# A change to a kernel

A Trainium2 kernel in raw Bass. Each change is traced through the code before it is run; then its result is given, and at the end why.

## The inputs

From the reference program:

~~~python
kernel_name = 'mk_gnn_resnorm_d4_gnn_r8_f1b6bf'
~~~

The reference program's inputs, by name, type and shape:

~~~text
x: float32 [6250, 128]
src: int32 [100000]
dst: int32 [100000]
edge_attr_128: float32 [100000, 128]
L0_gnn_w1: float32 [128, 128]
L0_gnn_b1: float32 [128]
L0_gnn_we: float32 [128, 128]
L0_gnn_be: float32 [128]
L0_gnn_eps: float32 []
L0_gnn_gn_weight: float32 [128]
L0_gnn_gn_bias: float32 [128]
L0_gnn_gn_mean_scale: float32 [128]
L1_gnn_W_w: float32 [128, 128]
L1_gnn_W_b: float32 [128]
L1_gnn_a_w: float32 [256, 1]
L1_gnn_a_b: float32 [1]
L2_gnn_Wq: float32 [128, 128]
L2_gnn_bq: float32 [128]
L2_gnn_Wk: float32 [128, 128]
L2_gnn_bk: float32 [128]
L2_gnn_Wv: float32 [128, 128]
L2_gnn_bv: float32 [128]
L3_gnn_re_w1: float32 [384, 256]
L3_gnn_re_b1: float32 [256]
L3_gnn_re_w2: float32 [256, 128]
L3_gnn_re_b2: float32 [128]
L3_gnn_oe_w1: float32 [128, 256]
L3_gnn_oe_b1: float32 [256]
L3_gnn_oe_w2: float32 [256, 128]
L3_gnn_oe_b2: float32 [128]
L3_gnn_ea_w1: float32 [256, 256]
L3_gnn_ea_b1: float32 [256]
L3_gnn_ea_w2: float32 [256, 128]
L3_gnn_ea_b2: float32 [128]
~~~

## The kernel

This version passes the check below. Parts that the changes do not touch are left out, as marked.

~~~python
from contextlib import ExitStack
import numpy as np
import concourse.bass as bass
from concourse import mybir
from concourse.alu_op_type import AluOpType as ALU
F32 = mybir.dt.float32
BF16 = mybir.dt.bfloat16
I32 = mybir.dt.int32
ACT = mybir.ActivationFunctionType
AX = mybir.AxisListType
P = 128
N, E, D = 6250, 100000, 128
HID = 256
HEADS, HD = 8, 16
NT = 50
NP = NT * P
RT = (N + P - 1) // P
ET = (E + P - 1) // P
EP = ET * P
PAD_NODE = RT * P - 1
G = 4
# ... lines 22 to 32 stand in the diff
    taken = []
# ... lines 34 to 43 left out
def pipeline(eng, iters, per, *stages, lags=None, loads=0):
    lags = lags or range(len(stages))
    last = max(lags)
    begin = loads + per * max(0, -(-(last - loads) // per))
    rounds = (iters * per - begin) // per
    def fixed(turns):
        for t in turns:
            for stage, lag in zip(stages, lags):
                if 0 <= t - lag < iters * per:
                    stage(*divmod(t - lag, per))
    fixed(range(begin))
    with eng.Fori(0, rounds) as m:
        for t in range(begin, begin + per):
# ... lines 57 to 62 stand in the diff
        skip_runtime_bounds_check_because="the step table is clamped to this range when it is made")
    return vals
def phase_tables(nc, k, table0, table, agg):
    with ExitStack() as c:
        sb = lambda n, s, d: c.enter_context(nc.sbuf_tensor(n, s, d))
        sem = semaphores(nc, c, "t_")
# ... lines 69 to 83 left out
        ek = sb("t_ek", [P, 2, SB], I32)
# ... lines 85 to 92 left out
        hi_idx = sb("t_hi_idx", [P, ST], I32)
        loi = sb("t_loi", [P, SB, P], I32)
# ... lines 95 to 101 stand in the diff
        tabled, begun, table_stored = sem("tabled"), sem("begun"), sem("table_stored")
# ... lines 103 to 105 left out
        with nc.Block() as block:
            @block.sync
            def _(sp):
# ... lines 109 to 111 left out
                first = [(k.w["L0_gnn_w1t"][:], k.small["L0_gnn_w1t"]),
                         (k.X[:], k.small["x"].rearrange("(t p) d -> p t d", p=P)),
                         (k.b["L0_gnn_b1"][:], k.small["L0_gnn_b1"].to_broadcast([P, D])),
                         (k.b["L0_gnn_be"][:], k.small["L0_gnn_be"].to_broadcast([P, D])),
# ... lines 116 to 121 stand in the diff
                small += [(k.b[n][:], k.small[n].to_broadcast([P, k.small[n].shape[1]])) for n in ROWS_RESIDENT[2:]]
                small += [(k.kv_b[:, h * D:(h + 1) * D], k.small[n].to_broadcast([P, D]))
# ... lines 124 to 136 left out
                for n in range(2):
                    sp.dma_start(k.ek[n][0:1, :], k.ek_dram[n:n + 1, :]).then_inc(got, 16)
                for g, (at, n) in enumerate(quads):
                    sp.wait_ge(tabled, g + 1)
                    sp.dma_start(flat(table0, at, n), flat(table, at, n)).then_inc(table_stored, 16)
# ... lines 142 to 147 stand in the diff
            @block.gpsimd
            def _(g):
                g.iota(step_i[:], pattern=[[P, SB]], base=0, channel_multiplier=1).then_inc(const, 1)
                g.iota(k.lane_i[:], pattern=[[1, P]], base=0, channel_multiplier=0).then_inc(const, 1)
# ... lines 152 to 160 left out
            def _(v):
                n = [0]
                def link(ins):
                    n[0] += 1
                    ins.then_inc(chain, 1)
                    v.wait_ge(chain, n[0])
# ... lines 167 to 231 left out
                v.sem_inc(conv, 3)
                for j in range(SB):
                    v.wait_ge(turned, 2 * j + 2)
# ... lines 235 to 242 stand in the diff
                link(v.scalar_tensor_tensor(out=alive[:], in0=relf[:], scalar=float(P), in1=alive[:],
# ... lines 244 to 249 stand in the diff
            @block.scalar
            def _(a):
                a.wait_ge(spread, 1)
# ... lines 253 to 298 left out
def phase_linear(nc, k, name, X, W, cols, bias, OUT, tables=(), also=None, scale=1.0, parts=None, extra=(),
                 storing=None, after=None):
    with ExitStack() as c:
        sb = lambda n, s, d: c.enter_context(nc.sbuf_tensor(name + n, s, d))
        sem = semaphores(nc, c, name)
        tile = sb("_tile", [P, NG, 4, P], F32)
        tile_t = sb("_tile_t", [P, NG, 4, P], F32)
        staged, turned, copied, product, added, stored = (
            sem(n) for n in ("_staged", "_turned", "_copied", "_product", "_added", "_stored"))
# ... lines 308 to 320 left out
                def stage(i, j):
                    v.tensor_copy(tile[:, j, 0:SIZES[j], :], X[:, tiles(i, j), :]).then_inc(staged, 1)
# ... lines 323 to 403 left out
    def link(ins):
        n[0] += 1
        ins.then_inc(sem, 1)
        v.wait_ge(sem, n[0])
    return link
class Norm:
# ... lines 410 to 413 left out
        sb = lambda n, s: c.enter_context(nc.sbuf_tensor(name + n, s, F32))
        self.stats = sb("stats", [P, NT, 6])
        self.mean, self.half, self.root, self.shift = (sb(n, [P, NT]) for n in ("mean", "half", "root", "shift"))
        self.counted, self.ask, self.rooted, self.known, self.done, self.scaled = (
            sem(n) for n in ("counted", "ask", "rooted", "known", "done", "scaled"))
    def vector(self, link, v, Y, OUT):
        of_cut = lambda cut: (b[:, cut] for b in (self.mean, self.half, self.root, self.shift))
        for n, cut in enumerate(self.CUTS):
# ... lines 422 to 434 left out
        for n, cut in enumerate(self.CUTS):
# ... lines 436 to 443 left out
    def scalar(self, a, Y, OUT):
        for n, cut in enumerate(self.CUTS):
            a.wait_ge(self.ask, n + 1)
            self.nc.scalar.activation(self.half[:, cut], self.root[:, cut], ACT.Sqrt).then_inc(self.rooted, 1)
        for n, cut in enumerate(self.CUTS):
            a.wait_ge(self.known, n + 1)
            for t in range(cut.start + self.ON_VECTOR, cut.stop):
# ... lines 451 to 535 stand in the diff
                v.wait_ge(marked, 2)
                v.scalar_tensor_tensor(out=hi, in0=hi, scalar=1.0, in1=live, op0=ALU.add, op1=ALU.mult).then_inc(marked, 1)
                v.wait_ge(marked, 3)
# ... lines 539 to 574 stand in the diff
        sb = lambda n, s, d: c.enter_context(nc.sbuf_tensor("n0_" + n, s, d))
        sem = semaphores(nc, c, "n0_")
# ... lines 577 to 634 left out
                    pe.matmul(k.psum[:, n, 0:D], k.ones[:], total[:, n, :], start=True, stop=True).then_inc(have, 1)
# ... lines 636 to 642 stand in the diff
        @block.gpsimd
        def _(g):
            g.tensor_tensor(S2, Hs, a_w[1], ALU.mult).then_inc(multiplied, 1)
        @block.vector
# ... lines 647 to 660 stand in the diff
        at = [0]
# ... lines 662 to 667 left out
        count16 = c.enter_context(nc.sbuf_tensor("o_count16", [P, SB, NT], BF16))
# ... lines 669 to 672 left out
        node, nought = take([P, SB]), take([P, NT])
        table = take([P, SB], I32)
        chain, cast, summed, digits_known, stored, table_known, kept, got = (
            sem(n) for n in ("chain", "cast", "summed", "digits_known", "stored", "table_known", "kept", "got"))
        with nc.Block() as block:
# ... lines 678 to 713 left out
            def _(sp):
# ... lines 715 to 719 left out
                with nc.allow_non_contiguous_dma(reason="a column per block of steps"):
                    sp.dma_start(k.order_dram[0].rearrange("(j p) -> p j", p=P), table).then_inc(kept, 16)
                sp.wait_ge(kept, 16)
# ... lines 723 to 736 stand in the diff
        used += U * NT
        wide = room16[:, used:].bitcast(F32)
        away = wide[:, 0:U * P].rearrange("p (j e) -> p j e", j=PER)
        picked = wide[:, U * P:U * P + U * WIDE].rearrange("p (j q n) -> p j q n", j=PER, q=G8)
        placed = wide[:, U * (P + WIDE):U * (P + WIDE + NT)].rearrange("p (j q n) -> p j q n", j=PER, q=G8)
# ... lines 742 to 747 stand in the diff
        rel_used, lo_used, lo_ready, mask_ready, scored, placed_done, expanded, read, place_read, rows_ready, slot_free = (
            sem(n) for n in ("rel_used", "lo_used", "lo_ready", "mask_ready", "scored", "placed", "expanded", "read",
                             "place_read", "rows_ready", "slot_free"))
        chain, ready, preset, bias_in, sp_turn, pool_turn = (
            sem(n) for n in ("chain", "ready", "preset", "bias_in", "sp_turn", "pool_turn"))
# ... lines 753 to 756 left out
        with nc.Block() as block:
# ... lines 758 to 774 left out
            def _(pe):
# ... lines 776 to 780 left out
                        regs["node"] = load_steps(nc, pe, k.ek[1], i * U, RT - 1)
# ... lines 782 to 787 left out
                def score(i, j):
# ... lines 789 to 791 left out
# ... lines 792 to 800 stand in the diff
                def expand(i, j):
                    n = PER * i + j
# ... lines 803 to 813 stand in the diff
# ... lines 814 to 836 left out
            def _(v):
                link_no = [0]
                def link(ins):
                    link_no[0] += 1
                    ins.then_inc(preset, 1)
                    v.wait_ge(preset, link_no[0])
# ... lines 843 to 845 left out
# ... lines 846 to 853 stand in the diff
                    v.wait_ge(rel_in[j], 16 * i + 16)
                    v.wait_ge(rows_ready, 2 * (PER * i + j) + 2)
                    v.tensor_scalar(is_rel[:, j, :], rel[:, j, :], k.part[:, 0:1], None, ALU.is_equal).then_inc(rel_used, 1)
# ... lines 857 to 902 left out
            def _(g):
                with g.Fori(0, ITERS) as i:
                    for u in range(U):
# ... lines 906 to 908 left out
                        if u % G == 0:
# ... lines 910 to 917 stand in the diff
    with ExitStack() as c:
        sem = semaphores(nc, c, "x_")
# ... lines 920 to 948 left out
def phase_attend(nc, k, by_src, agg, room):
    SLOTS = 8
    TURNS = STEPS // (SLOTS * G)
    with ExitStack() as c:
        sem = semaphores(nc, c, "a_")
# ... lines 954 to 960 stand in the diff
# ... lines 961 to 1000 left out
                def one_hot(i, g):
                    v.wait_ge(group_in[g], 16 * i + 16)
                    v.wait_ge(product, SLOTS * i + g + 1)
                    v.tensor_tensor(oh[:, g], k.lane[:].unsqueeze(1).to_broadcast([P, G, P]),
                                    ring[:, g * G:(g + 1) * G, D + 1:D + 2].to_broadcast([P, G, P]),
                                    ALU.is_equal).then_inc(oh_ready, 1)
# ... lines 1007 to 1009 left out
                        regs["node"] = load_steps(nc, v, k.order, n * G, NT - 1)
# ... lines 1011 to 1020 left out
        sem = semaphores(nc, c, "b_")
# ... lines 1022 to 1032 left out
def phase_heads_edges(nc, k, table, Q3, agg, AW, room, before):
    with ExitStack() as c:
        sb = lambda n, s, d: c.enter_context(nc.sbuf_tensor("h_" + n, s, d))
        sem = semaphores(nc, c, "h_")
        idx = sb("idx", [P, U], I32)
        rows = room[:, 0:U * 2 * D].rearrange("p (u d) -> p u d", d=2 * D)
# ... lines 1039 to 1047 stand in the diff
        oht_ready, oh_ready, product, kq_ready, clipped, weighed, msg_ready, spread, added, zero, chain = (
            sem(n) for n in ("oht_ready", "oh_ready", "product", "kq_ready", "clipped", "weighed", "msg_ready", "spread",
# ... lines 1050 to 1052 left out
        with nc.Block() as block:
# ... lines 1054 to 1077 left out
                        regs["node"] = load_steps(nc, pe, k.ek[1], i * U, RT - 1)
# ... lines 1079 to 1105 left out
            def _(v):
# ... lines 1107 to 1111 left out
                v.sem_inc(msg_ready, GROUPS)
# ... lines 1113 to 1119 stand in the diff
                    v.wait_ge(rel_in[j], 16 * i + 16)
                    v.tensor_scalar(oht[:, j % 2, :], rel[:, j, :], k.part[:, 0:1], None, ALU.is_equal).then_inc(oht_ready, 1)
                def sum_matrix(i, j):
                    v.wait_ge(spread, GROUPS * i + j + 1)
# ... lines 1124 to 1151 left out
                            regs["node"] = load_steps(nc, v, k.ek[1], i * U, RT - 1)
# ... lines 1153 to 1163 left out
        sem = semaphores(nc, c, "g_")
# ... lines 1165 to 1182 left out
def phase_relation_edges(nc, k, table, D3, agg, before):
    with ExitStack() as c:
        sb = lambda n, s, d: c.enter_context(nc.sbuf_tensor("r_" + n, s, d))
        sem = semaphores(nc, c, "r_")
        room = k.X[:].rearrange("p t d -> p (t d)")
        rows = room[:, 0:U * HID].rearrange("p (u d) -> p u d", d=HID)
        msg = room[:, U * HID:U * HID + 2 * G * HID].rearrange("p (h q d) -> p h q d", h=2, d=HID)
# ... lines 1190 to 1196 stand in the diff
        row_in = k.row_in
        idx_ready, pool_turn, sp_turn = sem("idx_ready"), sem("pool_turn"), sem("sp_turn")
        oht_ready, oh_ready, product, summed, msg_ready, spread, added, zero = (
            sem(n) for n in ("oht_ready", "oh_ready", "product", "summed", "msg_ready", "spread", "added", "zero"))
# ... lines 1201 to 1203 left out
        with nc.Block() as block:
# ... lines 1205 to 1235 left out
                        regs["node"] = load_steps(nc, pe, k.ek[1], i * U, RT - 1)
# ... lines 1237 to 1264 left out
            def _(v):
# ... lines 1266 to 1268 left out
                v.sem_inc(summed, 2 * GROUPS)
# ... lines 1270 to 1276 stand in the diff
                    v.wait_ge(rel_in[j], 16 * i + 16)
                    v.tensor_scalar(oht[:, j % 2, :], rel[:, j, :], k.part[:, 0:1], None, ALU.is_equal).then_inc(oht_ready, 1)
# ... lines 1279 to 1297 left out
                def add_sums(q):
                    def add_one(i, j):
                        if j == 0 and q == 0:
                            regs["node"] = load_steps(nc, v, k.ek[1], i * U, RT - 1)
                        n = GROUPS * i + j
                        if q == 0:
                            v.wait_ge(spread, n + 3)
                        t = bass.ds(regs["node"][G * j + q], 1)
                        v.wait_ge(added, G * n + q + 2 * G)
                        v.tensor_tensor(agg[:, t, :], agg[:, t, :], sums(j, q).unsqueeze(1), ALU.add).then_inc(added, 1)
                    return add_one
# ... lines 1309 to 1312 left out
        sb = lambda n, s, d: c.enter_context(nc.sbuf_tensor("u_" + n, s, d))
        sem = semaphores(nc, c, "u_")
# ... lines 1315 to 1329 left out
        weighed, folded, fold_copied, deg_turned, row_made, staged, turned, copied, hidden, active, product, added = (
            sem(n) for n in ("weighed", "folded", "fold_copied", "deg_turned", "row_made", "staged", "turned", "copied",
                             "hidden", "active", "product", "added"))
# ... lines 1333 to 1400 left out
                def stage(i, j):
                    if not (isinstance(i, int) and i == 0):
                        v.wait_ge(x_in[1], 16)
                    v.tensor_copy(tile[j][:, 0, :].rearrange("p (t d) -> p t d", d=P), k.X[:, tiles(i, j), :])
                    for f in range(2):
                        ins = v.tensor_copy(tile[j][:, 1 + f, :].rearrange("p (t d) -> p t d", d=P),
                                            agg[:, tiles(i, j), f * P:(f + 1) * P])
                    ins.then_inc(staged, 1)
# ... lines 1409 to 1431 left out
        sem = semaphores(nc, c, "z_")
# ... lines 1433 to 1461 left out
def build(nc, ap, out):
    k = Kit()
    k.small = ap
    k.ea_t, k.src, k.dst = ap["ea_t"], ap["src"], ap["dst"]
    dram = lambda n, s, d: nc.dram_tensor(n, s, d, kind="Internal").ap()
# ... lines 1467 to 1471 left out
    k.lo_rows = dram("lo_rows", (ST, P), BF16)
    table0 = dram("table0", (NP, D), F32)
# ... lines 1474 to 1480 stand in the diff
        k.psum = c.enter_context(nc.psum_tensor("psum", [P, 8, 512], F32))
        k.lane_i, k.part_i = sb("lane_i", [P, P], I32), sb("part_i", [P, 1], I32)
        k.lane, k.part, k.minus_part = sb("lane", [P, P], F32), sb("part", [P, 1], F32), sb("minus_part", [P, 1], F32)
        k.ident, k.ones = sb("ident", [P, P], F32), sb("ones", [P, P], F32)
        k.earlier, k.ones16, k.worth = sb("earlier", [P, P], BF16), sb("ones16", [P, P], BF16), sb("worth", [P, P], BF16)
        k.worth_of, k.step_no = sb("worth_of", [P, 4], F32), sb("step_no", [P, SB], F32)
        k.hi_rows, k.count = sb("hi_rows", [P, SB, P], BF16), sb("count", [P, SB, ITERS], F32)
# ... lines 1488 to 1496 stand in the diff
        k.kv = sb("w_kv", [P, 2 * D], F32)
        k.b = {n: sb("b_" + n, [P, ap[n].shape[1]], F32) for n in ROWS_RESIDENT}
# ... lines 1499 to 1505 stand in the diff
        k.kv_stored, k.ps_stored = c.enter_context(nc.semaphore("kv_stored")), c.enter_context(nc.semaphore("ps_stored"))
        k.turn_free = c.enter_context(nc.semaphore("turn_free"))
        k.X = sb("X", [P, NT, D], F32)
        R1 = sb("R1", [P, NT, 256], F32)
        r1 = R1[:].rearrange("p t d -> p (t d)")
        half1 = lambda b: r1[:, b * NT * D:(b + 1) * NT * D].rearrange("p (t d) -> p t d", d=D)
        agg = half1(0)
        phase_tables(nc, k, tiled(table0), half1(1), agg)
# ... lines 1514 to 1532 stand in the diff
        stores = phase_linear(nc, k, "l2", k.X[:], k.kv[:], 2 * D, k.kv_b[:], R1[:], tables=[(None, None, tiled(table_kv))],
                              storing=k.kv_stored)
        phase_linear(nc, k, "l3", k.X[:], k.w["L2_gnn_Wq"][:], D, k.b["L2_gnn_bq"][:], upper,
# ... lines 1536 to 1563 stand in the diff
        arrays[name] = np.ascontiguousarray(inputs[name])
    for name in ROWS:
        arrays[name] = np.asarray(inputs[name]).reshape(1, -1)
# ... lines 1567 to 1570 left out
    arrays = layout(inputs)
# ... lines 1572 to 1578 left out
~~~

## The check

Each version is built for the chip and then run in the instruction-level simulator with its race detector on. The run must end, and the outputs must be finite and agree with the reference within bounds. A version can fail by a data race, a semaphore race, a deadlock, NaN or inf, wrong values, a read of memory that it has not written, or a refusal by the build. The simulator fills memory that was never written with NaN and refuses most reads of bytes that still belong to an earlier tile. The race detector takes semaphore waits and drains, with what follows from them, as order. Queue order serves between TensorE's matmuls and transposes, except in the row-tile case below; on another engine it does not order a compute instruction's write after an earlier compute instruction's read, whatever the distance. It also counts as data races, when nothing orders them, two engines on one PSUM bank and 32-partition quadrant, reads included; two matmuls from different row tiles of one tiling mode into one bank and quadrant; and two Pool instructions in which different Q7 cores both read or both write the same 16 partitions, the cores being counted from each operand's start partition. A wait on an engine's compute instruction covers its earlier compute instructions. Most reads of SBUF or PSUM bytes last written under another tensor's name are refused, padding included.

## Change 1, to the kernel above

~~~diff
--- before.py
+++ after.py
@@ -22,11 +22,14 @@
 GROUPS = 4
 U = G * GROUPS
 ITERS = 2 * -(-(ET + RT - 1) // (2 * U))
+RING = 64
+TILE_GROUPS = -(-ET // G)
+CYCLES = -(-ET // U)
+TILE_COLS = (CYCLES + 1) * U
 STEPS = ITERS * U
 SB = -(-(STEPS + U) // P)
 ST = SB * P
 ROW = D + 2
-FAR = float(2 ** 18)
 EPS = 1e-5
 NEG = -3.0e38
 def semaphores(nc, c, prefix):
@@ -57,6 +60,19 @@
             for stage, lag in zip(stages, lags):
                 stage(m + (t - lag) // per, (t - lag) % per)
     fixed(range(begin + rounds * per, iters * per + last))
+def staggered(eng, per, *stages, loads=0):
+    rounds = (min(lag + count for _, lag, count in stages) - loads) // per
+    def fixed(turns):
+        for t in turns:
+            for stage, lag, count in stages:
+                if 0 <= t - lag < count:
+                    stage(*divmod(t - lag, per))
+    fixed(range(loads))
+    with eng.Fori(0, rounds) as m:
+        for t in range(loads, loads + per):
+            for stage, lag, _ in stages:
+                stage(m + (t - lag) // per, (t - lag) % per)
+    fixed(range(loads + rounds * per, max(lag + count for _, lag, count in stages)))
 def load_steps(nc, eng, row, first, top, count=U):
     _, vals = nc.values_load_multi_w_load_instructions(
         row[0:1, bass.ds(first, count)], engines=[eng.engine], min_val=0, max_val=top,
@@ -95,7 +111,7 @@
         loaded, spread, rows, gathered = sem("loaded"), sem("spread"), sem("rows"), k.gathered
         weighted, edges_known, copied = sem("weighted"), sem("edges_known"), sem("copied")
         chain, stored, turned, const, got = sem("chain"), sem("stored"), sem("turned"), sem("const"), sem("got")
-        conv, tables = sem("conv"), sem("tables")
+        conv, tables, idx_in = sem("conv"), sem("tables"), sem("idx_in")
         tile_t = sb("t_tile_t", [P, 2, 4, P], F32)
         b1e = sb("t_b1e", [P, D], F32)
         x_in, x_turned, x_copied, x_product = sem("x_in"), sem("x_turned"), sem("x_copied"), sem("x_product")
@@ -116,6 +132,7 @@
                          (k.one_eps[:], k.small["L0_gnn_eps"].to_broadcast([P, 1]))]
                 for to, of in first:
                     sp.dma_start(to, of).then_inc(x_in, 16)
+                sp.dma_start(k.tile_idx, k.small["src_by_lane"]).then_inc(idx_in, 16)
                 small = [(k.w[n][:].rearrange("p (r d) -> p r d", d=k.small[n].shape[1]),
                           k.small[n].rearrange("(r p) d -> p r d", p=P)) for n in RESIDENT[1:]]
                 small += [(k.kv[:, 0:D], k.small["L2_gnn_Wk"]), (k.kv[:, D:2 * D], k.small["L2_gnn_Wv"])]
@@ -142,6 +159,7 @@
                 sp.wait_ge(conv, 3)
                 sp.dma_start(k.rel_rows.rearrange("(j p) e -> p j e", p=P), relh[:]).then_inc(stored, 16)
                 sp.dma_start(k.lo_rows.rearrange("(j p) e -> p j e", p=P), lof[:]).then_inc(stored, 16)
+                sp.wait_ge(idx_in, 16)
                 sp.wait_ge(stored, 64)
                 sp.wait_ge(got, 32)
                 sp.wait_ge(table_stored, 16 * len(quads))
@@ -235,8 +253,8 @@
                     link(v.tensor_copy(k.rel_cols[:, j * P:(j + 1) * P], k.psum[:, 2 * (j % 2), 0:P]))
                     link(v.tensor_copy(k.src_cols[:, j * P:(j + 1) * P], k.psum[:, 2 * (j % 2) + 1, 0:P]))
                     v.sem_inc(k.turn_free, 1)
-                link(v.tensor_copy(k.src_idx[:], k.src_cols))
-                link(v.tensor_scalar(hi_idx[:], k.src_idx[:], 7, None, ALU.arith_shift_right))
+                link(v.tensor_copy(hi_idx[:], k.src_cols[:]))
+                link(v.tensor_scalar(hi_idx[:], hi_idx[:], 7, None, ALU.arith_shift_right))
                 link(v.tensor_copy(k.hi_cols, hi_idx[:]))
                 link(v.tensor_scalar(srcg[:], srcg[:], 7, None, ALU.arith_shift_right))
                 link(v.tensor_scalar(alive[:], relf[:], 0.0, None, ALU.is_ge))
@@ -244,6 +262,8 @@
                                             op0=ALU.is_lt, op1=ALU.mult))
                 link(v.scalar_tensor_tensor(out=alive[:], in0=srcg[:], scalar=1.0, in1=alive[:], op0=ALU.add, op1=ALU.mult))
                 link(v.tensor_scalar(k.hi_rows[:], alive[:], -1.0, None, ALU.add))
+                v.wait_ge(got, 32)
+                link(v.tensor_scalar(k.slot[:], k.ek[0][:], RING - 1, None, ALU.bitwise_and))
                 v.wait_ge(weighted, 16 * (len(RESIDENT) + len(ROWS_RESIDENT) + 5))
                 link(v.tensor_scalar(k.b["L2_gnn_bq"][:], k.b["L2_gnn_bq"][:], HD ** -0.5, None, ALU.mult))
                 link(v.memset(k.none[:], 0.0))
@@ -451,85 +471,93 @@
                 ins = self.nc.scalar.activation(OUT[:, t, :], Y[:, t, :], ACT.Identity, bias=self.shift[:, t:t + 1],
                                                 scale=self.root[:, t:t + 1])
             ins.then_inc(self.scaled, 1)
-def phase_conv_edges(nc, k, table, agg, room, before, by_src):
+def phase_conv_edges(nc, k, table, agg, room, by_src):
     with ExitStack() as c:
         sb = lambda n, s, d: c.enter_context(nc.sbuf_tensor("c0_" + n, s, d))
         sem = semaphores(nc, c, "c0_")
-        idx = sb("idx", [P, U], I32)
-        ea = room[:, 0:U * P].rearrange("p (u e) -> p u e", e=P)
-        rows = room[:, U * P:U * (P + D)].rearrange("p (u d) -> p u d", d=D)
-        msg = sb("msg", [P, 2, G, D], F32)
+        idx = sb("idx", [P, 2, U], I32)
+        ring = room[:, 0:RING * D].rearrange("p (u d) -> p u d", d=D)
+        rows = room[:, RING * D:(RING + U) * D].rearrange("p (u d) -> p u d", d=D)
+        ea = room[:, (RING + U) * D:(RING + 2 * U) * D].rearrange("p (j e) -> p j e", e=G * P)
         oh = sb("oh", [P, 2, G, P], F32)
-        same_high = sb("same_high", [P, SB, P], BF16)
-        matched, counted, marked, fill_done = sem("matched"), sem("counted"), sem("marked"), sem("fill_done")
-        filled = by_src.rearrange("(t p) d -> p t d", p=P)
-        ea_in = [sem(f"ea_in{u}") for u in range(U)]
+        ea_in = [sem(f"ea_in{j}") for j in range(GROUPS)]
         row_in = k.row_in
         ea_free, row_free, idx_ready, pool_turn = sem("ea_free"), sem("row_free"), sem("idx_ready"), sem("pool_turn")
         product, summed, msg_ready, oh_ready, spread, added = (
             sem(n) for n in ("product", "summed", "msg_ready", "oh_ready", "spread", "added"))
+        same_high = sb("same_high", [P, SB, P], BF16)
+        matched, counted, marked, fill_done = sem("matched"), sem("counted"), sem("marked"), sem("fill_done")
+        filled = by_src[0:STEPS * P, :].rearrange("(t p) d -> p t d", p=P)
+        PER = RING // G
+        TURNS = PER // GROUPS
+        STEP_GROUPS = STEPS // G
+        of_ring = lambda j: ring[:, G * j:G * j + G, :]
         with nc.Block() as block:
             @block.sync
             def _(sp):
-                with sp.Fori(0, ITERS) as i:
-                    tile = load_steps(nc, sp, k.ek[0], i * U, ET - 1)
-                    for u in range(U):
-                        if u % G == 0:
-                            sp.wait_ge(ea_free, GROUPS * i + u // G + 1)
-                        sp.dma_start(ea[:, u, :], k.ea_t[:, bass.ds(tile[u] * P, P)]).then_inc(ea_in[u], 16)
+                def load(i, j):
+                    sp.wait_ge(ea_free, PER * i + j + 1)
+                    sp.dma_start(ea[:, j % GROUPS, :], k.ea_t[:, bass.ds((PER * i + j) * (G * P), G * P)]
+                                 ).then_inc(ea_in[j % GROUPS], 16)
+                staggered(sp, PER, (load, 0, TILE_GROUPS))
             @block.gpsimd
             def _(g):
-                with g.Fori(0, ITERS) as i:
-                    for u in range(U):
-                        if u % G == 0:
-                            g.wait_ge(idx_ready, GROUPS * i + u // G + 1)
-                            g.wait_ge(row_free, GROUPS * i + u // G + 1)
-                            g.sem_inc(pool_turn, 1)
+                def gather(i, j):
+                    if j % GROUPS == 0:
+                        g.wait_ge(idx_ready, TURNS * i + j // GROUPS + 1)
+                    g.wait_ge(row_free, PER * i + j + 1)
+                    g.sem_inc(pool_turn, 1)
+                    for q in range(G):
+                        u = G * (j % GROUPS) + q
                         g.indirect_dma_start(out=rows[:, u, :], out_offset=None, in_=table,
-                                             in_offset=bass.IndirectOffsetOnAxis(ap=idx[:, u:u + 1], axis=0)
+                                             in_offset=bass.IndirectOffsetOnAxis(ap=idx[:, j // GROUPS % 2, u:u + 1], axis=0)
                                              ).then_inc(row_in[u], 16)
+                staggered(g, PER, (gather, 0, TILE_GROUPS))
             @block.tensor
             def _(pe):
                 pe.sem_inc(ea_free, GROUPS)
                 pe.sem_inc(spread, 2)
+                regs = {}
                 def edge_product(i, j):
-                    pe.wait_ge(summed, GROUPS * i + j + 1)
+                    n = PER * i + j
+                    pe.wait_ge(summed, n + 1)
+                    pe.wait_ge(ea_in[j % GROUPS], 16 * (TURNS * i + j // GROUPS) + 16)
                     for q in range(G):
-                        pe.wait_ge(ea_in[G * j + q], 16 * i + 16)
-                        mm = pe.matmul(k.psum[:, j % 2, q * D:(q + 1) * D], ea[:, G * j + q, :], k.w["L0_gnn_wet"][:],
-                                       start=True, stop=True)
-                        if q == G - 1:
-                            mm.then_inc(product, 1)
-                    pe.wait_ge(product, GROUPS * i + j + 1)
+                        mm = pe.matmul(k.psum[:, j % 2, q * D:(q + 1) * D], ea[:, j % GROUPS, q * P:(q + 1) * P],
+                                       k.w["L0_gnn_wet"][:], start=True, stop=True)
+                    mm.then_inc(product, 1)
+                    pe.wait_ge(product, n + 1)
                     pe.sem_inc(ea_free, 1)
                 def sum_into_nodes(i, j):
-                    pe.wait_ge(msg_ready, GROUPS * i + j + 1)
-                    pe.wait_ge(oh_ready, GROUPS * i + j + 1)
-                    pe.wait_ge(added, G * (GROUPS * i + j) + G)
+                    n = PER * i + j
+                    if j % GROUPS == 0:
+                        regs["slot"] = load_steps(nc, pe, k.slot, n * G, RING - 1)
+                    pe.wait_ge(msg_ready, min(n + 1, TILE_GROUPS) if isinstance(n, int) else n + 1)
+                    pe.wait_ge(oh_ready, n + 1)
+                    pe.wait_ge(added, G * n + G)
                     for q in range(G):
-                        mm = pe.matmul(k.psum[:, 2 + j % 2, q * D:(q + 1) * D], oh[:, j % 2, q, :], msg[:, j % 2, q, :],
-                                       start=True, stop=True)
+                        mm = pe.matmul(k.psum[:, 2 + j % 2, q * D:(q + 1) * D], oh[:, j % 2, q, :],
+                                       ring[:, bass.ds(regs["slot"][G * (j % GROUPS) + q], 1), :], start=True, stop=True)
                     mm.then_inc(spread, 1)
-                pipeline(pe, ITERS, GROUPS, edge_product, sum_into_nodes)
+                staggered(pe, PER, (edge_product, 0, TILE_GROUPS), (sum_into_nodes, 1, STEP_GROUPS), loads=1)
             @block.scalar
             def _(a):
-                with a.Fori(0, ITERS) as i:
-                    for j in range(GROUPS):
-                        nc.scalar.dma_start(filled[:, bass.ds(i * U + j * G, G), :],
-                                            k.fill[:].unsqueeze(1).to_broadcast([P, G, ROW])).then_inc(fill_done, 16)
-                        a.wait_ge(summed, GROUPS * i + j + 3)
-                        nc.scalar.activation(msg[:, j % 2], msg[:, j % 2], ACT.Silu).then_inc(msg_ready, 1)
-                a.wait_ge(fill_done, 16 * GROUPS * ITERS)
+                def act(i, j):
+                    a.wait_ge(summed, PER * i + j + 3)
+                    nc.scalar.activation(of_ring(j), of_ring(j), ACT.Silu).then_inc(msg_ready, 1)
+                def fill(i, j):
+                    nc.scalar.dma_start(filled[:, bass.ds((PER * i + j) * G, G), :],
+                                        k.fill[:].unsqueeze(1).to_broadcast([P, G, ROW])).then_inc(fill_done, 16)
+                staggered(a, PER, (act, 0, TILE_GROUPS), (fill, 0, STEP_GROUPS))
+                a.wait_ge(fill_done, 16 * STEP_GROUPS)
             @block.vector
             def _(v):
                 v.sem_inc(summed, 2)
                 v.sem_inc(row_free, GROUPS)
                 v.sem_inc(added, 2 * G)
-                def stage(i, j):
-                    v.tensor_copy(idx[:, G * j:G * j + G], k.src_idx[:, bass.ds(i * U + G * j, G)]).then_inc(idx_ready, 1)
-                for j in range(GROUPS):
-                    stage(0, j)
-                rel, hi, live = k.rel_cols[:], k.hi_cols, msg[:].rearrange("p a q d -> p (a q d)")[:, 0:ST]
+                for n in range(2):
+                    v.tensor_copy(idx[:, n, :], k.tile_idx[:, n * U:(n + 1) * U]).then_inc(idx_ready, 1)
+                rel, hi, live = k.rel_cols[:], k.hi_cols, oh[:].rearrange("p a q d -> p (a q d)")[:, 0:ST]
                 v.tensor_scalar(live, rel, 0.0, None, ALU.is_ge).then_inc(marked, 1)
                 v.wait_ge(marked, 1)
                 v.scalar_tensor_tensor(out=live, in0=rel, scalar=float(P), in1=live, op0=ALU.is_lt, op1=ALU.mult).then_inc(marked, 1)
@@ -539,36 +567,47 @@
                 v.tensor_scalar(hi, hi, -1.0, None, ALU.add).then_inc(marked, 1)
                 v.wait_ge(marked, 4)
                 def match_high(i, j):
-                    if j == 0:
-                        v.tensor_scalar(same_high[:], k.hi_rows[:], k.lane[:, bass.ds(i, 1)], None, ALU.is_equal).then_inc(matched, 1)
+                    if j % GROUPS == 0:
+                        v.tensor_scalar(same_high[:], k.hi_rows[:], k.lane[:, bass.ds(TURNS * i + j // GROUPS, 1)], None,
+                                        ALU.is_equal).then_inc(matched, 1)
                 def count_high(i, j):
-                    if j == 2:
-                        v.wait_ge(matched, i + 1)
-                        v.tensor_reduce(k.count[:, :, bass.ds(i, 1)], same_high[:], AX.X, ALU.add).then_inc(counted, 1)
-                def front(i, j):
-                    v.wait_ge(spread, GROUPS * i + j + 1)
+                    if j % GROUPS == 2:
+                        n = TURNS * i + j // GROUPS
+                        v.wait_ge(matched, n + 1)
+                        v.tensor_reduce(k.count[:, :, bass.ds(n, 1)], same_high[:], AX.X, ALU.add).then_inc(counted, 1)
+                def one_hot(i, j):
+                    n = PER * i + j
+                    v.wait_ge(spread, n + 1)
                     v.tensor_tensor(oh[:, j % 2], k.lane[:].unsqueeze(1).to_broadcast([P, G, P]),
-                                    k.rel_cols[:, bass.ds(i * U + G * j, G)].unsqueeze(2).to_broadcast([P, G, P]),
+                                    k.rel_cols[:, bass.ds(n * G, G)].unsqueeze(2).to_broadcast([P, G, P]),
                                     ALU.is_equal).then_inc(oh_ready, 1)
-                    v.wait_ge(product, GROUPS * i + j + 1)
+                def message(i, j):
+                    n = PER * i + j
+                    v.wait_ge(product, n + 1)
                     for q in range(G):
-                        v.wait_ge(row_in[G * j + q], 16 * i + 16 * (before + 1))
-                    v.tensor_tensor(msg[:, j % 2].rearrange("p q d -> p (q d)"), k.psum[:, j % 2, :],
-                                    rows[:, G * j:G * j + G, :].rearrange("p q d -> p (q d)"), ALU.add).then_inc(summed, 1)
-                    v.wait_ge(summed, GROUPS * i + j + 3)
+                        v.wait_ge(row_in[G * (j % GROUPS) + q], 16 * (TURNS * i + j // GROUPS) + 16)
+                    v.tensor_tensor(of_ring(j).rearrange("p q d -> p (q d)"), k.psum[:, j % 2, :],
+                                    rows[:, G * (j % GROUPS):G * (j % GROUPS) + G, :].rearrange("p q d -> p (q d)"),
+                                    ALU.add).then_inc(summed, 1)
+                    v.wait_ge(summed, n + 3)
                     v.sem_inc(row_free, 1)
-                    stage(i + 1, j)
+                def next_idx(i, j):
+                    n = TURNS * i + j // GROUPS + 2
+                    if j % GROUPS == GROUPS - 1 and not (isinstance(n, int) and n >= CYCLES):
+                        v.tensor_copy(idx[:, j // GROUPS % 2, :], k.tile_idx[:, bass.ds(n * U, U)]).then_inc(idx_ready, 1)
                 regs = {}
-                def back(i, j):
-                    if j == 0:
-                        regs["node"] = load_steps(nc, v, k.ek[1], i * U, RT - 1)
-                    v.wait_ge(spread, GROUPS * i + j + 3)
+                def add_sums(i, j):
+                    n = PER * i + j
+                    if j % GROUPS == 0:
+                        regs["node"] = load_steps(nc, v, k.ek[1], n * G, RT - 1)
+                    v.wait_ge(spread, n + 3)
                     for q in range(G):
-                        t = regs["node"][G * j + q]
-                        v.wait_ge(added, G * (GROUPS * i + j) + q + 2 * G)
+                        t = regs["node"][G * (j % GROUPS) + q]
+                        v.wait_ge(added, G * n + q + 2 * G)
                         v.tensor_tensor(agg[:, bass.ds(t, 1), :], agg[:, bass.ds(t, 1), :],
                                         k.psum[:, 2 + j % 2:3 + j % 2, q * D:(q + 1) * D], ALU.add).then_inc(added, 1)
-                pipeline(v, ITERS, GROUPS, match_high, front, back, count_high, lags=(0, 0, 1, 0), loads=1)
+                staggered(v, PER, (match_high, 0, STEP_GROUPS), (one_hot, 0, STEP_GROUPS), (message, 0, TILE_GROUPS),
+                          (next_idx, 0, TILE_GROUPS), (add_sums, 1, STEP_GROUPS), (count_high, 0, STEP_GROUPS), loads=1)
                 v.wait_ge(counted, ITERS)
 def phase_conv_nodes(nc, k, Y, S1):
     with ExitStack() as c:
@@ -636,7 +675,6 @@
 def phase_scores_nodes(nc, k, Hs, S, S2):
     with ExitStack() as c:
         sem = semaphores(nc, c, "s1_")
-        score = c.enter_context(nc.sbuf_tensor("s1_score", [P, 2, NT], F32))
         chain, multiplied = sem("chain"), sem("multiplied")
         block = c.enter_context(nc.Block())
         a_w = [k.b["L1_gnn_a_w"][:, n * D:(n + 1) * D].unsqueeze(1).to_broadcast([P, NT, D]) for n in range(2)]
@@ -647,14 +685,9 @@
         def _(v):
             link = vector_chain(chain, v)
             link(v.tensor_tensor(S, Hs, a_w[0], ALU.mult))
-            link(v.tensor_reduce(score[:, 0, :], S, AX.X, ALU.add))
+            link(v.tensor_reduce(k.src_score[:], S, AX.X, ALU.add))
             v.wait_ge(multiplied, 1)
-            link(v.tensor_reduce(score[:, 1, :], S2, AX.X, ALU.add))
-            for n, parts in enumerate((k.src_score, k.dst_score)):
-                for part in range(3):
-                    link(v.tensor_copy(parts[:, :, part], score[:, n, :]))
-                    if part < 2:
-                        link(v.tensor_tensor(score[:, n, :], score[:, n, :], parts[:, :, part], ALU.subtract))
+            link(v.tensor_reduce(k.dst_score[:, :, 0], S2, AX.X, ALU.add))
 def phase_order(nc, k, room):
     with ExitStack() as c:
         sem = semaphores(nc, c, "o_")
@@ -723,14 +756,15 @@
                 sp.dma_start(k.order[0:1, :], k.order_dram[0:1, :]).then_inc(got, 16)
                 sp.wait_ge(got, 16)
                 sp.wait_ge(stored, 48)
-def phase_permute(nc, k, H3, scores, by_src, room, room16):
+def phase_permute(nc, k, H, scores, by_src, room, room16):
     G8 = 8
     PER = U // G8
-    WIDE = NT + 3
+    WIDE = NT + 1
     with ExitStack() as c:
         sem = semaphores(nc, c, "p_")
-        rel, lo, is_rel, is_lo = (room16[:, n * U * P:(n + 1) * U * P].rearrange("p (j e) -> p j e", j=PER) for n in range(4))
-        used = 4 * U * P
+        rel, lo = (room16[:, n * U * P:(n + 1) * U * P].rearrange("p (j e) -> p j e", j=PER) for n in range(2))
+        is_rel, is_lo = (room16[:, n * U * P:(n + 2) * U * P].bitcast(F32).rearrange("p (j e) -> p j e", j=PER) for n in (2, 4))
+        used = 6 * U * P
         mask = room16[:, used:used + U * WIDE].rearrange("p (j q n) -> p j q n", j=PER, q=G8)
         used += U * WIDE
         digits = room16[:, used:used + U * NT].rearrange("p (j n) -> p j n", j=PER)
@@ -742,6 +776,7 @@
         rows = room[:, 0:U * ROW].rearrange("p (u d) -> p u d", d=ROW)
         pen, far = (room[:, U * ROW + n * ST:U * ROW + (n + 1) * ST] for n in range(2))
         idx = c.enter_context(nc.sbuf_tensor("p_idx", [P, U], I32))
+        spill = c.enter_context(nc.sbuf_tensor("p_spill", [P, 1], F32))
         part = c.enter_context(nc.sbuf_tensor("p_part", [P, 4, U], F32))
         rel_in, lo_in, digit_in = ([sem(f"{n}_in{j}") for j in range(PER)] for n in ("rel", "lo", "digit"))
         row_out = k.row_out
@@ -792,9 +827,7 @@
                     pe.wait_ge(read, n + 1)
                     for q in range(G8):
                         cols = k.psum[:, j, q * WIDE:(q + 1) * WIDE]
-                        for p in range(3):
-                            pe.matmul(cols[:, 0:NT], is_lo[:, j, q * P:(q + 1) * P], k.src_score[:, :, p],
-                                      start=(p == 0), stop=(p == 2))
+                        pe.matmul(cols[:, 0:NT], is_lo[:, j, q * P:(q + 1) * P], k.src_score[:], start=True, stop=True)
                         mm = pe.matmul(cols[:, NT:WIDE], is_rel[:, j, q * P:(q + 1) * P],
                                        k.dst_score[:, bass.ds(regs["node"][G8 * j + q], 1), :], start=True, stop=True)
                     mm.then_inc(scored, 1)
@@ -803,11 +836,9 @@
                     for h in range(2):
                         pe.wait_ge(rows_ready, 2 * n + h + 1)
                         for q in range(G * h, G * h + G):
-                            for p in range(3):
-                                mm = pe.matmul(k.psum[:, 4 + 2 * j + h, (q % G) * D:(q % G + 1) * D],
-                                               is_rel[:, j, q * P:(q + 1) * P],
-                                               H3[:, bass.ds(regs["node"][G8 * j + q], 1), p, :],
-                                               start=(p == 0), stop=(p == 2))
+                            mm = pe.matmul(k.psum[:, 4 + 2 * j + h, (q % G) * D:(q % G + 1) * D],
+                                           is_rel[:, j, q * P:(q + 1) * P], H[:, bass.ds(regs["node"][G8 * j + q], 1), :],
+                                           start=True, stop=True)
                         mm.then_inc(expanded, 1)
                 pipeline(pe, ITERS, PER, place, score, expand, lags=(0, 0, 0))
             @block.scalar
@@ -846,8 +877,10 @@
                 v.sem_inc(read, PER)
                 v.sem_inc(place_read, PER)
                 v.memset(mask[:, :, :, NT:WIDE], 1.0)
-                link(v.tensor_scalar(far, k.hi_cols, 0.0, FAR, ALU.is_lt, ALU.mult))
-                link(v.scalar_tensor_tensor(out=pen, in0=k.src_cols, scalar=float(N), in1=far, op0=ALU.is_ge, op1=ALU.add))
+                link(v.tensor_scalar(spill[:], k.part[:, 0:1], float(STEPS * P), None, ALU.add))
+                link(v.scalar_tensor_tensor(out=far, in0=k.hi_cols, scalar=0.0, in1=spill[:].to_broadcast([P, ST]),
+                                            op0=ALU.is_lt, op1=ALU.mult))
+                link(v.scalar_tensor_tensor(out=pen, in0=k.src_cols[:], scalar=float(N), in1=far, op0=ALU.is_ge, op1=ALU.add))
                 link(v.tensor_scalar(pen, pen, 0.0, NEG, ALU.is_gt, ALU.mult))
                 v.wait_ge(bias_in, 16)
                 def matrices(i, j):
@@ -910,8 +943,7 @@
                             g.wait_ge(rows_ready, 2 * n + u % G8 // G + 1 + 2 * PER)
                             g.sem_inc(pool_turn, 1)
                         g.indirect_dma_start(out=by_src, out_offset=bass.IndirectOffsetOnAxis(ap=idx[:, u:u + 1], axis=0),
-                                             in_=rows[:, u, :], in_offset=None,
-                                             bounds_check=STEPS * P - 1, oob_is_err=False).then_inc(row_out[u], 16)
+                                             in_=rows[:, u, :], in_offset=None).then_inc(row_out[u], 16)
                 for u in range(U):
                     g.wait_ge(row_out[u], 16 * ITERS)
 def phase_softmax(nc, k, scores):
@@ -954,7 +986,7 @@
         ring = room[:, 0:SLOTS * G * ROW].rearrange("p (s d) -> p s d", d=ROW)
         oh = room[:, SLOTS * G * ROW:SLOTS * G * (ROW + P)].rearrange("p (b q e) -> p b q e", b=SLOTS, q=G)
         weight = c.enter_context(nc.sbuf_tensor("a_weight", [P, SLOTS, G], F32))
-        tiled = by_src.rearrange("(t p) d -> p t d", p=P)
+        tiled = by_src[0:STEPS * P, :].rearrange("(t p) d -> p t d", p=P)
         group_in = [sem(f"group_in{n}") for n in range(SLOTS)]
         weighed, scaled, oh_ready, product, added, zero = (
             sem(n) for n in ("weighed", "scaled", "oh_ready", "product", "added", "zero"))
@@ -1039,9 +1071,10 @@
         rel = sb("rel", [P, GROUPS, G * P], BF16)
         oht = sb("oht", [P, 2, G * P], BF16)
         oh = sb("oh", [P, 2, G, P], F32)
-        kq = sb("kq", [P, G, D], F32)
         score = sb("score", [P, 2, G, HEADS], F32)
-        msg = room[:, U * 2 * D:U * 2 * D + 2 * G * AW].rearrange("p (b q w) -> p b q w", b=2, q=G)
+        used = U * 2 * D + 2 * G * AW
+        msg = room[:, U * 2 * D:used].rearrange("p (b q w) -> p b q w", b=2, q=G)
+        kq = room[:, used:used + G * D].rearrange("p (q d) -> p q d", d=D)
         rel_in = [sem(f"rel_in{n}") for n in range(GROUPS)]
         row_in = k.row_in
         idx_ready, pool_turn, sp_turn = sem("idx_ready"), sem("pool_turn"), sem("sp_turn")
@@ -1113,7 +1146,7 @@
                 v.sem_inc(spread, 2)
                 v.sem_inc(added, 2 * G)
                 def stage(i, j):
-                    v.tensor_copy(idx[:, G * j:G * j + G], k.src_idx[:, bass.ds(i * U + G * j, G)]).then_inc(idx_ready, 1)
+                    v.tensor_copy(idx[:, G * j:G * j + G], k.src_cols[:, bass.ds(i * U + G * j, G)]).then_inc(idx_ready, 1)
                 for j in range(GROUPS):
                     stage(0, j)
                 def expand_matrix(i, j):
@@ -1190,7 +1223,7 @@
         idx = sb("idx", [P, U], I32)
         ea = sb("ea", [P, U, P], F32)
         rel = sb("rel", [P, GROUPS, G * P], BF16)
-        oht = sb("oht", [P, 2, G * P], BF16)
+        oht = k.early_cols[:, 2 * G * P:3 * G * P].bitcast(BF16).rearrange("p (b e) -> p b e", b=2)
         oh = k.early_cols[:, 0:2 * G * P].rearrange("p (b q e) -> p b q e", b=2, q=G)
         ea_in = [sem(f"ea_in{u}") for u in range(U)]
         rel_in = [sem(f"rel_in{n}") for n in range(GROUPS)]
@@ -1270,7 +1303,7 @@
                 v.sem_inc(spread, 2)
                 v.sem_inc(added, 2 * G)
                 def stage(i, j):
-                    v.tensor_copy(idx[:, G * j:G * j + G], k.src_idx[:, bass.ds(i * U + G * j, G)]).then_inc(idx_ready, 1)
+                    v.tensor_copy(idx[:, G * j:G * j + G], k.src_cols[:, bass.ds(i * U + G * j, G)]).then_inc(idx_ready, 1)
                 for j in range(GROUPS):
                     stage(0, j)
                 def expand_matrix(i, j):
@@ -1474,7 +1507,7 @@
     table_kv = dram("table_kv", (NP, 2 * D), F32)
     table_ps = dram("table_ps", (NP, HID), F32)
     x_dram = dram("x_dram", (NP, D), F32)
-    by_src = dram("by_src", (STEPS * P, ROW), F32)
+    by_src = dram("by_src", (STEPS * P + P, ROW), F32)
     tiled = lambda t: t.rearrange("(t p) d -> p t d", p=P)
     with ExitStack() as c:
         sb = lambda n, s, d: c.enter_context(nc.sbuf_tensor(n, s, d))
@@ -1488,9 +1521,11 @@
         k.soft, k.fill = sb("soft", [P, 8], F32), sb("fill", [P, ROW], F32)
         k.degree = sb("degree", [P, NT], F32)
         k.is_node = sb("is_node", [P, NT - RT + 1], F32)
-        k.rel_cols, k.src_idx = sb("rel_cols", [P, ST], F32), sb("src_idx", [P, ST], I32)
-        k.early_cols = sb("early_cols", [P, 2 * ST], F32)
-        k.src_cols, k.hi_cols = k.early_cols[:, 0:ST], k.early_cols[:, ST:2 * ST]
+        k.rel_cols, k.src_cols = sb("rel_cols", [P, ST], F32), sb("src_cols", [P, ST], F32)
+        k.early_cols = sb("early_cols", [P, ST + TILE_COLS], F32)
+        k.hi_cols, k.tile_idx = k.early_cols[:, 0:ST], k.early_cols[:, ST:].bitcast(I32)
+        k.slot = sb("slot", [1, ST], I32)
+        k.order = k.slot
         k.ek = [sb("edge_tile", [1, ST], I32), sb("node_tile", [1, ST], I32)]
         k.one_eps = sb("one_eps", [P, 1], F32)
         k.w = {n: sb("w_" + n, [P, ap[n].shape[0] // P * ap[n].shape[1]], F32) for n in RESIDENT}
@@ -1499,7 +1534,7 @@
         k.kv_b = sb("b_kv", [P, 2 * D], F32)
         k.w_out, k.b_hid = sb("w_out", [P, 2, D], F32), sb("b_hid", [P, 2], F32)
         k.b_out, k.re_b2 = sb("b_out", [P, D], F32), sb("re_b2", [P, 1], F32)
-        k.table_b, k.none = sb("b_table", [P, D], F32), sb("b_none", [P, HID], F32)
+        k.table_b, k.none = sb("b_table", [P, D], F32), sb("b_none", [P, 1], F32)
         k.row_in = [c.enter_context(nc.semaphore(f"row_in{u}")) for u in range(U)]
         k.row_out = [c.enter_context(nc.semaphore(f"row_out{u}")) for u in range(U)]
         k.gathered = c.enter_context(nc.semaphore("gathered"))
@@ -1514,19 +1549,18 @@
         R3 = sb("R3", [P, NT * 3 * 256], BF16)
         r3 = R3[:].bitcast(F32)
         half3 = lambda b: r3[:, b * NT * D:(b + 1) * NT * D].rearrange("p (t d) -> p t d", d=D)
-        phase_conv_edges(nc, k, table0, agg, r3[:, NT * D:], 0, by_src)
+        phase_conv_edges(nc, k, table0, agg, r3, by_src)
         phase_conv_nodes(nc, k, agg, half1(1))
         upper = r3[:, 3 * NT * D // 2:][:, 0:NT * D].rearrange("p (t d) -> p t d", d=D)
         H3 = R3[:, 0:NT * 3 * D].rearrange("p (t n d) -> p t n d", n=3, d=D)
-        phase_linear(nc, k, "l1", k.X[:], k.w["L1_gnn_W_w"][:], D, k.b["L1_gnn_W_b"][:], half1(0), also=half1(1), parts=H3)
+        phase_linear(nc, k, "l1", k.X[:], k.w["L1_gnn_W_w"][:], D, k.b["L1_gnn_W_b"][:], half3(0))
         with ExitStack() as c1:
-            k.src_score = c1.enter_context(nc.sbuf_tensor("src_score", [P, NT, 3], BF16))
-            k.dst_score = c1.enter_context(nc.sbuf_tensor("dst_score", [P, NT, 3], BF16))
-            k.order = c1.enter_context(nc.sbuf_tensor("order", [1, ST], I32))
-            scores = r3[:, 3 * NT * D // 2:][:, 0:ST]
-            phase_scores_nodes(nc, k, half1(1), half1(0), upper)
+            k.src_score = c1.enter_context(nc.sbuf_tensor("src_score", [P, NT], F32))
+            k.dst_score = c1.enter_context(nc.sbuf_tensor("dst_score", [P, NT, 1], F32))
+            scores = r3[:, NT * D:][:, 0:ST]
+            phase_scores_nodes(nc, k, half3(0), half1(0), half1(1))
             phase_order(nc, k, r1)
-            phase_permute(nc, k, H3, scores, by_src, r1, R3[:, 3 * NT * D + 2 * ST:])
+            phase_permute(nc, k, half3(0), scores, by_src, r1, R3[:, 2 * NT * D + 2 * ST:])
             phase_softmax(nc, k, scores)
             phase_attend(nc, k, by_src, half1(0), r3)
         phase_attend_nodes(nc, k, half1(0), r3[:, 0:NT * D].rearrange("p (t d) -> p t d", d=D))
@@ -1536,28 +1570,31 @@
                      scale=HD ** -0.5, parts=H3, after=(k.kv_stored, stores))
         AW = D + HEADS + 1
         agg2 = r1[:, 0:NT * AW].rearrange("p (t w) -> p t w", w=AW)
-        phase_heads_edges(nc, k, table_kv, H3, agg2, AW, r3[:, 3 * NT * D // 2:], ITERS)
+        phase_heads_edges(nc, k, table_kv, H3, agg2, AW, r3[:, 3 * NT * D // 2:], CYCLES)
         phase_heads_nodes(nc, k, agg2, AW, half3(0), half3(1))
         w1 = k.w["L3_gnn_re_w1"]
-        stores = phase_linear(nc, k, "l4", k.X[:], w1[:, 0:HID], HID, k.none[:], R1[:], tables=[(None, None, tiled(table_ps))],
+        stores = phase_linear(nc, k, "l4", k.X[:], w1[:, 0:HID], HID, k.none[:].to_broadcast([P, HID]), R1[:], tables=[(None, None, tiled(table_ps))],
                               extra=[(tiled(x_dram), k.X[:])], storing=k.ps_stored)
         D3 = R3[:].rearrange("p (t n d) -> p t n d", n=3, d=HID)
         phase_linear(nc, k, "l5", k.X[:], w1[:, HID:2 * HID], HID, k.b["L3_gnn_re_b1"][:], R1[:], parts=D3,
                      extra=[(w1[:, 0:HID], ap["L3_gnn_ea_w1"][0:D, :]), (k.kv[:], ap["L3_gnn_ea_w1"][D:2 * D, :]),
                             (k.kv_b[:], ap["L3_gnn_re_w2t"])], after=(k.ps_stored, stores))
-        phase_relation_edges(nc, k, table_ps, D3, R1[:], 2 * ITERS)
+        phase_relation_edges(nc, k, table_ps, D3, R1[:], CYCLES + ITERS)
         phase_update_nodes(nc, k, tiled(x_dram), R1[:], half3(0), r3[:, NT * D:])
         phase_last_norm(nc, k, half3(0), out)
 def layout(inputs):
     x = np.zeros((NP, D), np.float32)
     x[:N] = inputs["x"]
-    ea_t = np.zeros((D, EP), np.float32)
+    ea_t = np.zeros((D, TILE_GROUPS * G * P), np.float32)
     ea_t[:, :E] = np.asarray(inputs["edge_attr_128"]).T
     arrays = {"x": x, "ea_t": ea_t}
     for name in ("src", "dst"):
         padded = np.full((EP,), PAD_NODE, np.int32)
         padded[:E] = inputs[name]
         arrays[name] = padded.reshape(ET, P)
+    of_tiles = np.full((TILE_COLS * P,), PAD_NODE, np.int32)
+    of_tiles[:E] = inputs["src"]
+    arrays["src_by_lane"] = np.ascontiguousarray(of_tiles.reshape(TILE_COLS, P).T)
     for to, of in TRANSPOSED.items():
         arrays[to] = np.ascontiguousarray(np.asarray(inputs[of]).T)
     for name in AS_THEY_ARE:
~~~

### Trace

1. Hunks, in order.
- Constants: RING=64; TILE_GROUPS=ceil(782/4)=196; CYCLES=49; TILE_COLS=800. FAR goes. STEPS=832, ITERS=52, SB=7, ST=896.
- `staggered` is a new loop helper with one count per stage.
- Tables: `idx_in`, a DMA into `k.tile_idx`, `hi_idx` made from `src_cols`, `k.slot` made from `k.ek[0]`.
- Conv edges: messages per edge tile in a 64-slot ring, 196 gather groups, 208 step groups, PSUM banks 0-3.
- Scores: fp32 `src_score` and `dst_score`. Permute: fp32 one-hots, one matmul each, spill rows instead of a bounds check.
- Attend: a slice of `by_src`. Heads: `kq` in `room`. Relation: `oht` in `early_cols`.
- Build: `src_cols` is its own tensor; `early_cols` [P,1696]; `slot`, also named `order`; `none` [P,1]; new R3 offsets and `before` counts. Layout: padded `ea_t`, `src_by_lane`.

2. Does `staggered` visit each turn once? On PE the stages are (0,196) and (1,208) with loads=1. Rounds are (196-1)//16=12. The fixed part runs t=0, the loop t=1..192, and the tail t=193..208. In the loop the lag-0 stage at t=16 is (m+1,0), and the lag-1 stage spans (m,0)..(m,15). Every turn is covered once, and no loop turn exceeds a count.

3. Can a message overwrite a ring slot still needed? Message n overwrites tiles 4n-64..4n-61. A merge of edge tiles and 49 node tiles uses tile t no later than step t+48, so the last step is 4n-13, in group n-4. `one_hot` runs first with `v.wait_ge(spread, n + 1)`; spread starts at 2, so sums 0..n-2 are complete. That covers group n-4. In the other direction sum n needs tiles up to 4n+3, and `pe.wait_ge(msg_ready, min(n + 1, TILE_GROUPS)...)` gives exactly those, capped at 196 in the tail.

4. Is `k.slot` written before PE loads registers from it? `v.wait_ge(got, 32)` precedes the AND; both `k.ek` DMAs are issued before SP's waits on `tabled` and `conv`, and `conv` is raised earlier on the vector queue. No printed cycle exists. The linked AND completes before the block ends. The later `k.order` load is a DMA to the same tensor, in a later block.

5. Index staging. Turns 0 and 1 are preloaded; `next_idx` at j%4==3 of turn c writes buffer c%2 for turn c+2. The message just before it waited on `row_in` for that group, earlier messages on the others, so the gathers have read their indices. In the loop the greatest turn is 47, so n=49 and columns 784..799 are read, inside 800 and filled by `np.full`. Turn 48 gives integer n=50 and is skipped.

6. Counts. `row_in[u]` gets 49 increments of 16 in conv; turn 48 waits for 16*49. Heads then has `before`=CYCLES and relation CYCLES+ITERS, matching. `row_free` and `ea_free` start at 4, with one increment per group.

7. PSUM in conv. Edge product n waits `summed` n+1, so message n-2 has left bank n%2. Sum n waits `added` 4n+4, with 8 preset, so adds through n-2 have left bank 2+n%2. Vector and PE are kept on opposite banks. At turn t the vector needs product t, which needs nothing of the vector later than message t-2, and sum t-1, which needs nothing of it later than message and one-hot t-1. No cycle appears.

8. Do the last twelve turns keep `same_high` safe? `match_high` rewrites it after `count_high` reads it on the same queue. Before turn 196 the `summed` wait of the next turn covers the read. Afterwards no message runs. `count_high` at turn 198 is followed at turn 199 by `add_sums`, whose q=1 wait is on the q=0 add issued after that read. This also covers the read.

9. `live` lies in `oh`, 896 of 1024 floats, and its last read is closed by `v.wait_ge(marked, 3)` before `one_hot` writes there.

10. Room sums. Conv uses (64+32)*128=12288 floats of 19200. Permute uses 12288+816+800+7328=21232 bf16 of 38400-12800-1792=23808. Heads uses 4096+1096+512=5704 floats of 9600. `oht` ends at column 1536 of 1696. H in half3(0) ends at 6400, where `scores` begins, and `room16` begins after `scores`; attend's `ring` and `oh` reuse that area only after softmax, and attend is not passed `scores`.

11. Space. The resident part grows by 3584 (`slot`) less 384 and 1020, about 2.2 KB. Conv loses 4096 of `msg`, heads and relation 2048 each, permute the 3584 of `order`. The total cannot be formed, because the weight lists are left out.

12. Operands. fp32 one-hots meet fp32 scores and H, 8*51=408 columns fit one bank, and each matmul is its own start/stop, so a cleared bit harms no sum; the Trainium skill on PSUM says the flag clears bits, not data. `src_cols` to int32 `idx` holds integers below 6400, exact. The `place` matmuls and the uses of `bias` in `phase_linear` are left out.

13. Spill rows. Dead lanes now get `far` = 106496+p, inside the 106624 rows, provided the masked place of a dead lane is zero (those lines are left out). Within one scatter the rows differ, which answers the Trainium skill's DMA rule on repeated indices. Could two scatters in flight hit one spill row? With sorted destinations and about 16 tiles per node tile, neighbouring steps of a crossing tile have complementary dead lanes; later crossings are about 16 steps on, near the slot-reuse distance. Steps 830 and 831 are padding; if every lane is dead there, both write rows 106496..106623, and the issuing loop prints no wait between them. Nothing reads these rows, since attend slices `by_src[0:STEPS*P, :]`, so values cannot suffer. Whether it is counted depends on the padding steps' indices, set in left-out lines, and on how the detector sees indirect destinations. This point stays open.

14. Weighing. Ring, indices, counts, banks and room sums all close. The riskiest new access of the main path is the vector write into the ring, closed by `v.wait_ge(spread, n + 1)`. The one open risk is a data race on spill rows between padding scatters, possible rather than shown. A pass is forecast, with modest confidence.

Verdict before the run: it passes the check (chance of passing: 58 in 100).

### Result

The version failed with a data race.

~~~text
RaceCondition: Single-core race (core 0)
WRITE(by_src) without proper synchronization with prior op WRITE(by_src) that updates row_out0 to 832, but this WRITE only waited on row_out0 >= 816. Both are SDMA packets (numbered per (queue, engine) ring, over the whole run, in the order their producers registered them): prior is packet #1614 on SWDGE queue 0 (qPoolDynamic) engine 0; current is packet #1628 on SWDGE queue 0 (qPoolDynamic) engine 0: same ring (engine 0), but no packet from #1614 up to (not including) #1628 carries DMB or WB, and a bit on the later packet itself orders nothing before it. Remedy: DMB or WB on the earlier packe [cut]
Prior Instruction I-6278 :  PL DMACopy out=[dt.float32@by_src_set:[[130, 106624], [1, 130]]] in=[dt.float32@R1_set:[[12800, 128], [1, 130]], dt.int32@p_idx_set:[[16, 128], [1, 1]], R[Pool_last_index_6276]] queue=qPoolDynamic mode=Copy oob_is_err=True cce_op=AluOpType.bypass single_packet=False ant_dge_precooked=False  update:S[row_out0]+=16
Current Instruction I-6337 :  PL DMACopy out=[dt.float32@by_src_set:[[130, 106624], [1, 130]]] in=[dt.float32@R1_set+1820:[[12800, 128], [1, 130]], dt.int32@p_idx_set+14:[[16, 128], [1, 1]], R[Pool_last_index_6335]] queue=qPoolDynamic mode=Copy oob_is_err=True cce_op=AluOpType.bypass single_packet=False ant_dge_precooked=False  update:S[row_out14]+=16
~~~

## Trying a fix

Step 13 left this open. Prior write I-6278 is `rows[:, 0, :]`, step 816; current I-6337 is slot 14, padding step 830. Its wait, `row_out0 >= 816`, omits the last scatter's rise to 832. Shared `spill` rows collide; each step nearby needs its own. The remedy text is cut.

~~~diff
--- before.py
+++ after.py
@@ -879,5 +879,8 @@
                 v.memset(mask[:, :, :, NT:WIDE], 1.0)
                 link(v.tensor_scalar(spill[:], k.part[:, 0:1], float(STEPS * P), None, ALU.add))
-                link(v.scalar_tensor_tensor(out=far, in0=k.hi_cols, scalar=0.0, in1=spill[:].to_broadcast([P, ST]),
+                link(v.scalar_tensor_tensor(out=far.rearrange("p (j e) -> p j e", e=P),
+                                            in0=k.lane[:].unsqueeze(1).to_broadcast([P, SB, P]), scalar=float(P),
+                                            in1=spill[:].unsqueeze(1).to_broadcast([P, SB, P]), op0=ALU.mult, op1=ALU.add))
+                link(v.scalar_tensor_tensor(out=far, in0=k.hi_cols, scalar=0.0, in1=far,
                                             op0=ALU.is_lt, op1=ALU.mult))
                 link(v.scalar_tensor_tensor(out=pen, in0=k.src_cols[:], scalar=float(N), in1=far, op0=ALU.is_ge, op1=ALU.add))
@@ -1508,5 +1511,5 @@
     table_ps = dram("table_ps", (NP, HID), F32)
     x_dram = dram("x_dram", (NP, D), F32)
-    by_src = dram("by_src", (STEPS * P + P, ROW), F32)
+    by_src = dram("by_src", (STEPS * P + P * P, ROW), F32)
     tiled = lambda t: t.rearrange("(t p) d -> p t d", p=P)
     with ExitStack() as c:
~~~

A dead lane p of step s now goes to row 106496 + 128*(s % 128) + p, at most 122879, the last of 122880 rows and exact in fp32. Steps sharing a row are 128 apart, on one slot and eight iterations apart, which the slot's wait orders. On-chip space is unchanged. Risks are the doubly broadcast `spill`, one more link on `preset`, and a second fault in later phases that the first one hid. A pass is more likely than not. Chance of passing: 80 in 100.

The patched version passed the check.

The run confirms that the spill-row overlap was the fault; the patched version was not run on a chip. The patch cures it: scatters that can be in flight together write disjoint rows, and they gain no wait. No overlap is given up and the change stays whole. It costs 16256 more rows of `by_src` in DRAM and one more linked vector instruction; 16 groups of rows would have been enough. No other printed place has this slip.

## Why change 1 failed

What decides is that one ring does not order a later packet's write after an earlier packet's write; the Trainium skill on DMA gives the completion semaphore as the order a kernel has. Before the change, `bounds_check=STEPS * P - 1, oob_is_err=False` protected these lines: dead lanes were out of range and wrote nothing. Values were never at risk, since `by_src[0:STEPS*P, :]` in conv and attend leaves the spill rows out.

The trace in hindsight. Step 13 asked the right question, "Could two scatters in flight hit one spill row?", and then left it open. It paired steps 830 and 831; the message names 816 and 830. It put other crossings aside as "near the slot-reuse distance" without counting them. Node tile 48 holds 6250-6144 = 106 nodes, about 1696 edges or 13 tiles. That places its first step near 816, in the same trip as padding step 830, 14 steps earlier and so inside the reuse distance of 16.

The step also made the verdict hang on "how the detector sees indirect destinations". The stated check counts two unordered writes of the same bytes as a race, and "the issuing loop prints no wait between them" had already been found. "Nothing reads these rows" answers only for values, not for the check. Step 14 then ranked this as possible and forecast a pass. The ring distance of step 3, the counts of step 6 and the permute sum of step 10 hold; the patched version leaves all three as they were and passes.

To carry over. When a scatter's dropped lanes are sent to a dump region instead of a bounds check, give scatters that can be in flight together separate rows, or put a completion wait between those that share one. Count the steps between users against the semaphore reuse distance, padding steps included. Rows that are never read still count as a write race here.
